# A change to a kernel

A Trainium2 kernel in Tile. Each change is traced through the code before it is run; then its result is given, and at the end why.

## The inputs

From the reference program:

~~~python
kernel_name = 'mk_decoder_postln_d1_seqx_r4_c090d8'
~~~

The reference program's inputs, by name, type and shape:

~~~text
x: float32 [4, 512, 512]
ctx_2048: float32 [4, 64, 512]
L0_attn_Wq: float32 [512, 512]
L0_attn_Wk: float32 [512, 512]
L0_attn_Wv: float32 [512, 512]
L0_attn_Wo: float32 [512, 512]
L0_xattn_ln_w: float32 [512]
L0_xattn_ln_b: float32 [512]
L0_xattn_wq: float32 [2048, 512]
L0_xattn_wq_scale: float32 []
L0_xattn_q_in_scale: float32 [512]
L0_xattn_wqx: float32 [2048, 512]
L0_xattn_wqx_scale: float32 []
L0_xattn_qx_in_scale: float32 [512]
L0_xattn_wk: float32 [1024, 512]
L0_xattn_wk_scale: float32 []
L0_xattn_k_in_scale: float32 [512]
L0_xattn_wv: float32 [1024, 512]
L0_xattn_wv_scale: float32 []
L0_xattn_v_in_scale: float32 [512]
L0_xattn_w_kv_x: float32 [2048, 512]
L0_xattn_qln_w: float32 [128]
L0_xattn_qln_b: float32 [128]
L0_xattn_kln_w: float32 [128]
L0_xattn_kln_b: float32 [128]
L0_xattn_qxln_w: float32 [128]
L0_xattn_qxln_b: float32 [128]
L0_xattn_kxln_w: float32 [128]
L0_xattn_kxln_b: float32 [128]
L0_xattn_wproj: float32 [512, 4096]
L0_xattn_proj_w_scale: float32 []
L0_xattn_proj_in_scale: float32 []
L0_xattn_proj_smooth: float32 [4096]
L0_ffn_w_gate_up: float32 [4096, 512]
L0_ffn_w_down: float32 [512, 2048]
~~~

## The kernel

This version passes the check below. Parts that the changes do not touch are left out, as marked.

~~~python
import math
from contextlib import ExitStack
import concourse.bass as bass
import concourse.tile as tile
from concourse import mybir
from concourse._compat import with_exitstack
from concourse.masks import make_identity
F32 = mybir.dt.float32
BF16 = mybir.dt.bfloat16
I32 = mybir.dt.int32
U16 = mybir.dt.uint16
F32R = mybir.dt.float32r
AF = mybir.ActivationFunctionType
ALU = mybir.AluOpType
AX = mybir.AxisListType
PSUM = bass.MemoryType.PSUM
P = 128
B, S, C = 4, 512, 512
SC = 64
NT = B * S // P
TPB = S // P
KC = C // P
G, HPG, D = 8, 2, 128
NH = G * HPG
# ... lines 25 to 27 left out
RND = 1.5 * 2.0**23
LN_W, LN_B = 0, 4
IN_SCALE = 8
SMOOTH = 24
QLN_W, QLN_B, QXLN_W, QXLN_B, KLN_W, KLN_B, KXLN_W, KXLN_B = range(56, 64)
NPAR = 64
# ... lines 34 to 53 left out
):
    nc = tc.nc
    sm_scale = 1.0 / math.sqrt(D)
    GP = G // 2
    nc.scalar.preload_act_table_set("natural_log_exp_and_others")
    def pool_in(stack, name, bufs, **kw):
        return stack.enter_context(tc.tile_pool(name=name, bufs=bufs, **kw))
    L, R = dict(side="left", reuse_waits="tile"), dict(side="right", reuse_waits="tile")
    const = pool_in(ctx, "const", 1)
    small = pool_in(ctx, "small", 6)
    xres = pool_in(ctx, "xres", 2 * TPB)
    keep = pool_in(ctx, "keep", 1, space=bass.MemoryType.DRAM)
    ident = const.tile([P, P], F32, name="ident")
# ... lines 67 to 69 left out
    x1d = [keep.tile([P, C], F32, name=f"x1d{t}", tag=f"x1d{t}") for t in range(NT)]
    x2d = [keep.tile([P, C], F32, name=f"x2d{t}", tag=f"x2d{t}") for t in range(NT)]
    def load_x(b, src, queue=nc.gpsimd):
        xb = [xres.tile([P, C], F32, name="x", tag="x") for _ in range(TPB)]
        for i in range(TPB):
            queue.dma_start(xb[i], src(b * TPB + i))
        return xb
    def rstd_of(var, scale=1.0):
        n = var.shape[1]
        y = small.tile([P, n], F32, name="rstd", tag=f"rstd{n}")
        nc.gpsimd.tensor_scalar(y, var, scale, EPS, ALU.mult, ALU.add)
        nc.gpsimd.tensor_tensor(y, y, nhalf[:, :n], ALU.pow)
        return y
    def layernorm(tiles, dsts):
        n = len(tiles)
        st = small.tile([P, n, 6], F32, name="ln_st", tag=f"ln_st{n}")
        mv = small.tile([P, n, 2], F32, name="ln_mv", tag=f"ln_mv{n}")
        for j in range(n):
            nc.vector.bn_stats(st[:, j, :], tiles[j])
            nc.vector.bn_aggr(mv[:, j, :], st[:, j, :])
        y = rstd_of(mv[:, :, 1])
        for j in range(n):
            nc.vector.tensor_scalar(
                dsts[j], tiles[j], mv[:, j, 0:1], y[:, j : j + 1], ALU.subtract, ALU.mult
            )
# ... lines 95 to 97 left out
    par_t = const.tile([P, NPAR], F32, name="par_t")
    scal_t = const.tile([P, 6], F32, name="scal_t")
    inv_t = const.tile([P, SMOOTH + 2 * NH - IN_SCALE], F32, name="inv_t")
    psc_t = const.tile([P, 1], F32, name="psc_t")
# ... lines 102 to 105 left out
    tinv_t = const.tile([P, 2], F32, name="tinv_t")
    rest_t = const.tile([P, 4 * G], F32, name="rest_t")
    flag_t = const.tile([P, 1], I32, name="flag_t")
    nrnd = const.tile([P, 1], F32, name="nrnd")
    nc.vector.memset(nrnd, -RND)
    ones = const.tile([P, P], F32, name="ones")
    nc.vector.memset(ones, 1.0)
    ident_h = const.tile([P, P], BF16, name="ident_h")
    nc.vector.tensor_copy(ident_h, ident)
    fqp = hat = hatk = lnp = quants = None
    def open_inputs(stack, right, n):
        nonlocal fqp, hat, hatk, lnp, quants
        fqp = pool_in(stack, "fqp", 1)
        hat = pool_in(stack, "hat", n)
        hatk = pool_in(stack, "hatk", 4) if n > 4 else hat
        lnp = pool_in(stack, "lnp", 4)
        quants = pool_in(right, "quants", 4, **R)
    inputs = ctx.enter_context(ExitStack())
# ... lines 124 to 130 stand in the diff
        nc.vector.tensor_scalar(y, y, 448.0, -448.0, ALU.min, ALU.max)
        nc.vector.tensor_scalar(m.bitcast(U16), y.bitcast(U16), 0x7F80, None, ALU.bitwise_and)
        nc.vector.tensor_scalar(m, m, 2.0**-6, 1.5 * 2.0**4, ALU.max, ALU.mult)
        nc.vector.tensor_tensor(y, y, m, ALU.add)
        nc.vector.tensor_tensor(dst, y, m, ALU.subtract)
    def quantise_steps(xb, ps_pool, tag):
        qa, xh, lns = {}, [], []
        def normalise():
            xh.extend(hat.tile([P, C], F32, name="xh", tag="hat") for _ in range(TPB))
            layernorm(xb, xh)
        def turn(c):
            pt = ps_pool.tile([P, 4, P], F32, name="pt", tag=tag)
            for i in range(TPB):
                nc.tensor.transpose(pt[:, i, :], xh[i][:, c * P : (c + 1) * P], ident)
            ln = lnp.tile([P, S], F32, name="lnT")
            nc.scalar.activation(
                ln, pt.rearrange("p i s -> p (i s)"), AF.Identity,
                scale=par_t[:, LN_W + c : LN_W + c + 1], bias=par_t[:, LN_B + c : LN_B + c + 1],
            )
            lns.append(ln)
        def quantise(w, c0):
            if c0 == 0:
                qa[w] = quants.tile([P, KC, S], F32R, name="qa", tag="qa")
            fp8_quant(
                qa[w][:, c0 : c0 + 2, :].rearrange("p c s -> p (c s)"),
                [(lns[c0 + j], inv_t[:, 4 * w + c0 + j : 4 * w + c0 + j + 1]) for j in range(2)], 2,
            )
        steps = [normalise]
        steps += [lambda c=c: turn(c) for c in range(KC)]
        steps += [lambda w=w, c=c: quantise(w, c) for w in (2, 3, 0, 1) for c in (0, 2)]
        return qa, steps
    wl_d = {
        (gp, w, c): keep.tile([P, 2, C], F32, name="wl_d", tag=f"wl{gp}_{w}_{c}")
        for gp in range(GP) for w in range(3) for c in range(KC)
    }
    wb_d = [keep.tile([P, 8, C], BF16, name="wb_d", tag=f"wb{gp}") for gp in range(GP)]
    kx_d = {(pr, g): keep.tile([P, P], F32, name="kx_d", tag=f"kx{pr}_{g}") for pr in range(2) for g in range(G)}
    vx_d = {(pr, g): keep.tile([P, D], F32, name="vx_d", tag=f"vx{pr}_{g}") for pr in range(2) for g in range(G)}
# ... lines 169 to 174 left out
    prep = pool_in(prep_stack, "prep", 2, **R)
# ... lines 176 to 191 left out
    def product(lhs, rhs, done, n=C):
        ps = psA.tile([P, C], F32, name="psA_", tag="psA")
# ... lines 194 to 196 left out
    class Feature:
        def __init__(self, b, *queue):
            self.b = b
            self.xb = load_x(b, lambda t: x[t * P : (t + 1) * P, :], *queue)
# ... lines 201 to 216 left out
        def turn(self, i):
            if i == 0:
                self.xT = act("xT")
            pt = psAt.tile([P, 4, P], F32, name="ptA", tag="ptA")
            transpose4(pt, self.xb[i], ident)
            nc.vector.tensor_copy(self.xT[:, :, i * P : (i + 1) * P], pt)
# ... lines 223 to 231 left out
        def scores(self):
            self.a = act("a1")
            def softmax(e, ps):
                nm = small.tile([P, 1], F32, name="nm")
                rs = small.tile([P, 1], F32, name="rsum")
# ... lines 237 to 245 left out
            for e in range(KC):
                product(
                    lambda c: w_q[:, c, e * P : (e + 1) * P], lambda c: self.h[:, c, :],
                    lambda ps: softmax(e, ps),
                )
                yield
        def output(self):
            for i in range(TPB):
                product(
                    lambda c: self.xT[:, c, i * P : (i + 1) * P], lambda c: self.z[:, c, :],
                    lambda ps: nc.vector.tensor_tensor(self.xb[i], ps, self.xb[i], ALU.add),
                )
                yield
            layernorm(self.xb, self.xb)
            for i in range(TPB):
                nc.sync.dma_start(x1d[self.b * TPB + i], self.xb[i])
    def split(dst, src, scale):
        nc.scalar.activation(dst[:, 0, :], src, AF.Copy, scale=scale)
        nc.vector.scalar_tensor_tensor(
            dst[:, 1, :], src, scale, dst[:, 0, :].bitcast(F32), ALU.mult, ALU.subtract
# ... lines 266 to 272 stand in the diff
        else:
            for j in range(2):
                src = wqkv[gs, :, c, K0 + j * D : K0 + (j + 1) * D]
                nc.sync.dma_start(r[:, 2 * j : 2 * j + 2, :], src.rearrange("g p n -> p g n"))
        yield
        m = 4 if w < 2 else 2
        mean = small.tile([P, m], F32, name="w_mean", tag=f"w_mean{m}")
        nc.vector.tensor_reduce(mean, r[:, :m, :], AX.X, ALU.add)
        nc.vector.scalar_tensor_tensor(
            r[:, :m, :], mean.unsqueeze(2).broadcast_to([P, m, D]), -1.0 / D, r[:, :m, :],
            ALU.mult, ALU.add,
        )
        d = prep.tile([P, 2, C], F32R, name="wd")
        for j, n, k in ((0, 4, w),) if w < 2 else ((0, 2, 2), (2, 2, 3)):
            split(
                d[:, :, j * D : (j + n) * D], r[:, j : j + n, :].rearrange("p h d -> p (h d)"),
                lsc_t[:, 4 * k + c : 4 * k + c + 1],
# ... lines 290 to 296 stand in the diff
        nc.scalar.copy(d, r)
        nc.sync.dma_start(wb_d[g // 2][:, 4 * (g % 2) + j, :], d)
        nc.gpsimd.tensor_tensor(r, r, d, ALU.subtract)
        nc.scalar.activation(r, r, AF.Abs, accum_out=rest_t[:, 4 * g + j : 4 * g + j + 1])
    wkv = []
    def load_context(g):
        wkv.append(prep.tile([P, KC, 2 * D], F32, name="wkv"))
        nc.gpsimd.dma_start(wkv[-1], wkvx[g])
    def prepare_context(g):
        w = wkv.pop(0)
        if g + 2 < G:
            load_context(g + 2)
        for pr in range(2):
            ps = psA.tile([P, C], F32, name="psA_", tag="psA")
            for c in range(KC):
                nc.tensor.matmul(
                    ps[:, : 2 * D], lhsT=ctT[pr][:, c, :], rhs=w[:, c, :],
                    start=(c == 0), stop=(c == KC - 1),
                )
            st = small.tile([P, 6], F32, name="kx_st")
            mv = small.tile([P, 2], F32, name="kx_mv")
            nc.vector.bn_stats(st, ps[:, :D])
            nc.vector.bn_aggr(mv, st)
            y = rstd_of(mv[:, 1:2])
            kv = prep.tile([P, 2, D], F32, name="kv", bufs=4)
            nc.vector.tensor_scalar(kv[:, 0, :], ps[:, :D], mv[:, 0:1], y, ALU.subtract, ALU.mult)
            nc.vector.tensor_copy(kv[:, 1, :], ps[:, D : 2 * D])
            nc.sync.dma_start(vx_d[pr, g], kv[:, 1, :])
            turned.append((pr, g, kv))
    def turn_context():
        pt = psAt.tile([P, 4, P], F32, name="ptA", tag="ptA")
        for j, (pr, g, kv) in enumerate(turned):
            nc.tensor.transpose(pt[:, j, :], kv[:, 0, :], ident)
        kT = prep.tile([P, 4, P], F32, name="kxT", bufs=1)
        n = len(turned)
        nc.scalar.activation(
            kT[:, :n, :], pt[:, :n, :], AF.Identity,
            scale=par_t[:, KXLN_W : KXLN_W + 1], bias=par_t[:, KXLN_B : KXLN_B + 1],
        )
        for j, (pr, g, kv) in enumerate(turned):
# ... lines 337 to 343 stand in the diff
    turned = []
    side_jobs = []
    for gp in range(GP):
        side_jobs += [lambda gp=gp, w=w, c=c: prepare_linear(gp, w, c) for w in (2, 0, 1) for c in range(KC)]
        side_jobs += [lambda g=2 * gp + j // 4, j=j % 4: prepare_proj(g, j) for j in range(8)]
    sums = [lambda j=j, i=i: ternary_mean(wgu, 8, j, i, 4 * j + i) for j in range(8) for i in range(4)]
    sums += [lambda j=j, i=i: ternary_mean(wdn, 4, j, i, 32 + 4 * j + i) for j in range(4) for i in range(4)]
    steps = []
    open_jobs = {0: [], 1: []}
    def advance(k, jobs, lag):
        begun = open_jobs[k]
        if jobs:
            begun.append(jobs.pop(0)())
            next(begun[-1])
        if len(begun) > lag or (begun and not jobs):
            for _ in begun.pop(0):
                pass
    done = [0]
    def run(part, extra=()):
        extra = list(extra)
        for _ in part:
            done[0] += 1
            if extra:
                extra.pop(0)()
            elif steps:
                steps.pop(0)()
            if done[0] > 8:
                advance(0, side_jobs, 3)
                if done[0] % 2:
                    advance(1, sums, 1)
        for f in extra:
            f()
    in_order = ctx.enter_context(ExitStack())
    in_order.enter_context(tc.manual_schedule(engines={mybir.EngineType.PE}))
    fa = [Feature(0, nc.sync)]
    w_vr = act("wv1")
    for w, src in ((w_vr, wv1), (w_k, wk1), (w_q, wq1)):
# ... lines 381 to 385 left out
    for pr in range(2):
# ... lines 387 to 392 left out
        pt = psAt.tile([P, 4, P], F32, name="ptA", tag="ptA")
# ... lines 394 to 402 left out
    for b in range(B):
        me, nxt = fa[b], fa[b + 1] if b + 1 < B else None
# ... lines 405 to 417 left out
        if b == 0:
            qa, quant = quantise_steps(me.xb, psAt, "ptA")
# ... lines 420 to 426 left out
        if b == 0:
            steps.extend(quant)
    for f in steps:
        f()
    while side_jobs or open_jobs[0]:
        advance(0, side_jobs, 3)
    while sums or open_jobs[1]:
        advance(1, sums, 1)
    for j, (lo, hi, count) in enumerate(((0, 32, 2 * F * C), (32, 48, F * C))):
        tot = small.tile([P, 1], F32, name="t_tot")
        nc.vector.tensor_reduce(tot, mag_t[:, lo:hi], AX.X, ALU.add)
        pm = psA.tile([P, C], F32, name="psA_", tag="psA")
        nc.tensor.matmul(pm[:, 0:1], lhsT=ones, rhs=tot, start=True, stop=True)
        nc.vector.tensor_scalar(tsc_t[:, j : j + 1], pm[:, 0:1], 1.0 / count, EPS, ALU.mult, ALU.max)
    nc.vector.reciprocal(tinv_t, tsc_t)
    tot = small.tile([P, 1], F32, name="t_tot")
    nc.vector.tensor_reduce(tot, rest_t, AX.X, ALU.add)
    pm = psA.tile([P, C], F32, name="psA_", tag="psA")
    nc.tensor.matmul(pm[:, 0:1], lhsT=ones, rhs=tot, start=True, stop=True)
# ... lines 446 to 456 stand in the diff
        prob = pool_in(stack, "prob", p, **L)
        probT = pool_in(stack, "probT", pt, **L)
# ... lines 459 to 493 stand in the diff
                nc.sync.dma_start(ws[c].bitcast(F32), wl_d[self.gp, w, c])
            return ws
        def linear(self, w, i):
            if i == 0:
                self.ws = self.load_linear(w)
                if w == 2:
                    self.qa = qas[self.b]
                    self.val = vals.tile([P, TPB, 2 * D], F32, name="val")
            ts = slice(i * P, (i + 1) * P)
            ps = ps_mm.tile([P, C], F32, name="pl", tag="mm")
            for a, at, n in ((2, 0, 256), (3, 256, 256)) if w == 2 else ((w, 0, C),):
                for c in range(KC):
                    for k in range(2):
                        nc.tensor.matmul(
                            ps[:, at : at + n], lhsT=self.qa[a][:, c, ts],
# ... lines 509 to 517 stand in the diff
                sc, bi = par_t[:, KLN_W : KLN_W + 1], par_t[:, KLN_B : KLN_B + 1]
            else:
                sc, bi = qp_t[:, 2 * w : 2 * w + 1], qp_t[:, 2 * w + 1 : 2 * w + 2]
# ... lines 521 to 545 stand in the diff
            pt = ps_t.tile([P, 4, P], F32, name="pt", tag="pt")
            transpose4(pt, p, ident)
            nc.scalar.copy(self.pT[:, :, i * P : (i + 1) * P], pt)
        def value(self, h):
            po = ps_mm.tile([P, S], F32, name="po", tag="mm")
            j = h // 2
            for c in range(TPB):
                nc.tensor.matmul(
# ... lines 554 to 702 stand in the diff
        if u + 1 < NU:
            units[u + 1] = Unit(u + 1)
        me = units[u]
# ... lines 706 to 734 stand in the diff
    def feed_forward():
        with ExitStack() as st:
            pool = lambda name, bufs, **kw: st.enter_context(tc.tile_pool(name=name, bufs=bufs, **kw))
            act = pool("act", 3, reuse_waits="tile")
            ps_h = pool("ps_h", 4, space=PSUM)
            ps_f = pool("ps_f", 3, space=PSUM)
            ps_d = pool("ps_d", 1, space=PSUM)
            def int8_rows(src, n, name, w_scale):
                sc = small.tile([P, 1], F32, name=f"{name}_sc")
                inv = small.tile([P, 1], F32, name=f"{name}_inv")
                ds = small.tile([P, 1], F32, name=f"{name}_ds")
                nc.vector.tensor_reduce(sc, src, AX.X, ALU.max, apply_absolute_value=True)
                nc.vector.tensor_scalar(sc, sc, EPS, 1.0 / 127.0, ALU.max, ALU.mult)
                nc.vector.reciprocal(inv, sc)
                nc.vector.tensor_tensor(ds, sc, w_scale, ALU.mult)
                xi = act.tile([P, n], BF16, name=f"{name}_i")
                r = src if n > C else act.tile([P, n], F32, name=f"{name}_r")
                for c in range(0, n, 2 * C):
                    cs = slice(c, min(c + 2 * C, n))
                    nc.gpsimd.tensor_scalar(r[:, cs], src[:, cs], inv, RND, ALU.mult, ALU.add)
                    nc.gpsimd.tensor_scalar(xi[:, cs], r[:, cs], 1.0, -RND, ALU.mult, ALU.add)
                return xi, ds
            class Token:
                def __init__(self, t):
                    self.t = t
                    self.x = xres.tile([P, C], F32, name="x", tag="x")
                    nc.sync.dma_start(self.x, x2d[t])
                    self.xi, self.ds = int8_rows(self.x, C, "xi", tsc_t[:, 0:1])
                def turn_in(self):
                    pt = ps_f.tile([P, 4, P], BF16, name="ptf")
# ... lines 765 to 783 left out
                def turn_mid(self, j):
                    pt = ps_f.tile([P, 4, P], BF16, name="ptf")
# ... lines 786 to 802 left out
            for t in range(NT + 2):
                me = toks[t] if t < NT else None
                back = toks[t - 2] if t >= 2 else None
                for j in range(4):
                    if me:
                        me.up(j)
# ... lines 809 to 811 left out
                        back.turn_mid(j)
                if t + 3 < NT:
                    toks.append(Token(t + 3))
                if back:
                    back.down()
    feed_forward()
    in_order.close()
    rest = nc.values_load(flag_t[0:1, 0:1], min_val=0, max_val=1)
    with tc.If(rest > 0):
        st = ExitStack()
# ... lines 822 to 852 stand in the diff
    import numpy as np
    def a(name):
        return np.asarray(i[name])
    def xa(name):
        return a("L0_xattn_" + name)
    def cols(v):
        return v.reshape(-1, P).T
    def heads(w, n):
        return w.reshape(G, n, KC, P).transpose(0, 3, 2, 1)
    cx = a("ctx_2048").reshape(2, 2, SC, KC, P).transpose(0, 4, 3, 1, 2)
    kvx = xa("w_kv_x").reshape(2, G * D, C)
    gu = a("L0_ffn_w_gate_up").reshape(2, 4, 512, KC, P).transpose(1, 0, 4, 3, 2)
    arrays = {
        "x": a("x").reshape(B * S, C),
# ... lines 867 to 871 left out
        "wqkv": np.concatenate(
            [heads(xa("wq"), HPG * D), heads(xa("wqx"), HPG * D), heads(xa("wk"), D), heads(xa("wv"), D)],
# ... lines 874 to 898 left out
def kernel(**inputs):
# ... lines 900 to 903 left out
    args = [
        nc.dram_tensor(name, v.shape, mybir.dt.from_np(v.dtype), kind="ExternalInput").ap()
        for name, v in arrays.items()
    ]
    args.append(nc.dram_tensor("out_0_dram", (B * S, C), F32, kind="ExternalOutput").ap())
# ... lines 909 to 912 left out
~~~

## The check

Each version is built for the chip and then run in the instruction-level simulator with its race detector on. The run must end, and the outputs must be finite and agree with the reference within bounds. A version can fail by a data race, a semaphore race, a deadlock, NaN or inf, wrong values, a read of memory that it has not written, or a refusal by the build. The simulator fills memory that was never written with NaN and refuses most reads of bytes that still belong to an earlier tile. Tile gives a tile its slot at its first write; tiles of one tag take their slots in the order in which the code first writes them, while other ready work may be reordered; a deadlock over slots is found when the kernel is built.

## Change 1, to the kernel above

~~~diff
--- before.py
+++ after.py
@@ -124,7 +124,7 @@
     right = ctx.enter_context(ExitStack())
     open_inputs(inputs, right, 8)
     def fp8_quant(dst, parts, n):
-        y = fqp.tile([P, n * S], BF16, name="fq_y", bufs=2)
+        y = fqp.tile([P, n * S], BF16, name="fq_y", bufs=4)
         m = fqp.tile([P, n * S], BF16, name="fq_m")
         for j, (src, inv) in enumerate(parts):
             nc.scalar.activation(y[:, j * S : (j + 1) * S], src, AF.Copy, scale=inv)
@@ -266,7 +266,7 @@
         )
     def prepare_linear(gp, w, c):
         gs = slice(2 * gp, 2 * gp + 2)
-        r = prep.tile([P, 4, D], F32, name="wr", bufs=7)
+        r = prep.tile([P, 4, D], F32, name="wr", bufs=6)
         if w < 2:
             src = wqkv[gs, :, c, QX0 * w : QX0 * w + 256].rearrange("g p n -> p g n")
             nc.sync.dma_start(r.rearrange("p (g h) d -> p g (h d)", g=2), src)
@@ -290,7 +290,7 @@
             )
         nc.sync.dma_start(wl_d[gp, w, c], d.bitcast(F32))
     def prepare_proj(g, j):
-        r = prep.tile([P, C], F32, name="wr", bufs=7)
+        r = prep.tile([P, C], F32, name="wr", bufs=6)
         nc.sync.dma_start(r, wproj[g, :, j, :])
         yield
         d = prep.tile([P, C], BF16, name="wb")
@@ -337,7 +337,7 @@
             nc.sync.dma_start(kx_d[pr, g], kT[:, j, :])
         turned.clear()
     def ternary_mean(w, n, j, i, at):
-        r = prep.tile([P, C], F32, name="wr", bufs=7)
+        r = prep.tile([P, C], F32, name="wr", bufs=6)
         nc.sync.dma_start(r, w[j, :, i * C : (i + 1) * C])
         yield
         nc.scalar.activation(r, r, AF.Abs, accum_out=mag_t[:, at : at + 1])
@@ -446,11 +446,11 @@
     nc.vector.tensor_scalar(flag_t, pm[:, 0:1], 0.0, None, ALU.not_equal)
     prep_stack.close()
     left.close()
-    wts = qkp = vals = prob = probT = cross = catq = wpp = ps_mm = ps_t = ps_s = None
+    wts = qkp = vals = prob = probT = cross = catq = wpp = raws = ps_mm = ps_t = ps_s = None
     turned_as = {0: ("qT", 5), 1: ("qxT", 4), 2: ("kT", 4)}
     parts = 1
-    def open_attention(stack, right, wl, v, p, pt, cq, wp):
-        nonlocal wts, qkp, vals, prob, probT, cross, catq, wpp, ps_mm, ps_t, ps_s
+    def open_attention(stack, right, wl, v, p, pt, cq, wp, raw):
+        nonlocal wts, qkp, vals, prob, probT, cross, catq, wpp, raws, ps_mm, ps_t, ps_s
         wts = pool_in(right, "wts", wl, **R)
         qkp = pool_in(stack, "qkp", 4, **L)
         vals = pool_in(stack, "vals", v, **L)
@@ -459,35 +459,82 @@
         cross = pool_in(stack, "cross", 2, **L)
         catq = pool_in(stack, "catq", cq, **L)
         wpp = pool_in(stack, "wpp", wp, **L)
+        if raw:
+            raws = pool_in(stack, "raws", 1, **L)
         ps_mm = pool_in(stack, "ps_mm", 4, space=PSUM)
         ps_t = pool_in(stack, "ps_t", 2, space=PSUM)
         ps_s = pool_in(stack, "ps_s", 2, space=PSUM)
     st = ExitStack()
-    open_attention(st, right, 8, 2, 4, 2, 6, 1)
-    def norm_heads(ps, n):
-        stt = small.tile([P, n, 3], F32, name="qk_st", tag=f"qk_st{n}")
-        for j in range(n // 2):
-            nc.vector.bn_stats(
-                stt[:, 2 * j : 2 * j + 2, :].rearrange("p a b -> p (a b)"),
-                ps[:, 2 * j * D : (2 * j + 2) * D].rearrange("p (h d) -> p d h", h=2),
+    open_attention(st, right, 8, 2, 4, 1, 6, 1, True)
+    class Later:
+        def __init__(self):
+            self.todo, self.slot = [], 0
+        def add(self, ready, due, cost, f):
+            at = sum(1 for e in self.todo if e[0] <= self.slot + due)
+            self.todo.insert(at, (self.slot + due, self.slot + ready, cost, f))
+        def run(self, room):
+            for e in list(self.todo):
+                due, ready, cost, f = e
+                if ready <= self.slot and (room > 0 or due <= self.slot):
+                    self.todo.remove(e)
+                    room -= cost
+                    f()
+    later = Later()
+    early = []
+    unscaled = []
+    fresh = []
+    def run_early():
+        while early:
+            early.pop(0)()
+    def statistics():
+        while fresh:
+            unit, w, i, ps = fresh.pop(0)
+            n = 2 if w == 2 else 4
+            stt = small.tile([P, n, 3], F32, name="qk_st", tag=f"qk_st{n}")
+            for j in range(n // 2):
+                nc.vector.bn_stats(
+                    stt[:, 2 * j : 2 * j + 2, :].rearrange("p a b -> p (a b)"),
+                    ps[:, 2 * j * D : (2 * j + 2) * D].rearrange("p (h d) -> p d h", h=2),
+                )
+            unscaled.append((unit, w, n, ps, rstd_of(stt[:, :, 2], 1.0 / D)))
+    def scale():
+        while unscaled:
+            unit, w, n, ps, y = unscaled.pop(0)
+            xn = (hat if n == 4 else hatk).tile([P, n, D], F32, name="xn", tag="hat")
+            nc.vector.tensor_tensor(
+                xn, ps[:, : n * D].rearrange("p (h d) -> p h d", h=n),
+                y.unsqueeze(2).broadcast_to([P, n, D]), ALU.mult,
             )
-        y = rstd_of(stt[:, :, 2], 1.0 / D)
-        xn = (hat if n == 4 else hatk).tile([P, n, D], F32, name="xn", tag="hat")
-        nc.vector.tensor_tensor(
-            xn, ps[:, : n * D].rearrange("p (h d) -> p h d", h=n),
-            y.unsqueeze(2).broadcast_to([P, n, D]), ALU.mult,
-        )
-        return xn
+            unit.xn[w].append(xn)
+    def flush():
+        statistics()
+        scale()
+        while early or later.todo:
+            run_early()
+            later.run(0)
+            later.slot += 1
     def head_inv(col):
         at = SMOOTH - IN_SCALE + col
         return inv_t[:, at : at + 1]
+    def round_later(y, dst, due):
+        n = y.shape[1]
+        m = fqp.tile([P, n], BF16, name="fq_m")
+        add = later.add
+        add(0, due + 1, 0.4, lambda: nc.vector.tensor_scalar(y, y, 448.0, -448.0, ALU.min, ALU.max))
+        add(0, due + 1, 0.4, lambda: nc.vector.tensor_scalar(
+            m.bitcast(U16), y.bitcast(U16), 0x7F80, None, ALU.bitwise_and))
+        add(0, due + 1, 0.4, lambda: nc.vector.tensor_scalar(
+            m, m, 2.0**-6, 1.5 * 2.0**4, ALU.max, ALU.mult))
+        add(0, due + 1, 0.7, lambda: nc.vector.tensor_tensor(y, y, m, ALU.add))
+        add(0, due + 1, 0.9, lambda: nc.vector.tensor_tensor(dst, y, m, ALU.subtract))
     class Unit:
         def __init__(self, u):
             self.b, self.gp = divmod(u, GP)
             self.xn = {0: [], 1: [], 2: []}
             self.qT, self.qxT, self.kT = [], [], []
-            self.cq = {0: [], 1: []}
-            self.vx = {}
+            self.cq = {}
+            self.half = {}
+            self.kx, self.vx = {}, {}
         def load_linear(self, w):
             ws = [wts.tile([P, 2, C], F32R, name="wl", tag="wl") for _ in range(KC)]
             for c in range(KC):
@@ -509,9 +556,9 @@
                             rhs=self.ws[c][:, k, at : at + n],
                             start=(c == 0 and k == 0), stop=(c == KC - 1 and k == 1),
                         )
-            self.xn[w].append(norm_heads(ps, 2 if w == 2 else 4))
+            fresh.append((self, w, i, ps))
             if w == 2:
-                nc.scalar.copy(self.val[:, i, :], ps[:, 2 * D :])
+                early.append(lambda: nc.scalar.copy(self.val[:, i, :], ps[:, 2 * D :]))
         def turn(self, w, j):
             dst, (name, n) = (self.qT, self.qxT, self.kT)[w], turned_as[w]
             if w == 2:
@@ -521,25 +568,28 @@
             pt = ps_t.tile([P, 4, P], F32, name="pt", tag="pt")
             for i in range(TPB):
                 nc.tensor.transpose(pt[:, i, :], self.xn[w][i][:, j, :], ident)
-            t = qkp.tile([P, S], F32, name=name, tag=name, bufs=n)
-            nc.scalar.activation(
-                t, pt.rearrange("p i s -> p (i s)"), AF.Identity, scale=sc, bias=bi
-            )
-            dst.append(t)
+            def copy():
+                t = qkp.tile([P, S], F32, name=name, tag=name, bufs=n)
+                nc.scalar.activation(
+                    t, pt.rearrange("p i s -> p (i s)"), AF.Identity, scale=sc, bias=bi
+                )
+                dst.append(t)
+            early.append(copy)
         def score(self, h, i):
-            ps = ps_s.tile([P, S], F32, name="ps", tag="pt")
+            self.ps = ps_s.tile([P, S], F32, name="ps", tag="pt")
             nc.tensor.matmul(
-                ps, lhsT=self.qT[h][:, i * P : (i + 1) * P], rhs=self.kT[h // 2],
+                self.ps, lhsT=self.qT[h][:, i * P : (i + 1) * P], rhs=self.kT[h // 2],
                 start=True, stop=True,
             )
-            p = prob.tile([P, S], F32, name="p", tag="p")
-            nm = small.tile([P, 1], F32, name="nm")
-            rs = small.tile([P, 1], F32, name="rsum")
-            nc.vector.tensor_reduce(nm, ps, AX.X, ALU.max, negate=True)
-            nc.scalar.activation(p, ps, AF.Exp, bias=nm, accum_out=rs)
-            nc.vector.reciprocal(rs, rs)
-            nc.gpsimd.tensor_scalar(p, p, rs, 1.0, ALU.mult, ALU.mult)
-            self.p = p
+            self.nm = small.tile([P, 1], F32, name="nm")
+            nc.vector.tensor_reduce(self.nm, self.ps, AX.X, ALU.max, negate=True)
+        def exponents(self):
+            self.p = prob.tile([P, S], F32, name="p", tag="p")
+            self.rs = small.tile([P, 1], F32, name="rsum")
+            nc.scalar.activation(self.p, self.ps, AF.Exp, bias=self.nm, accum_out=self.rs)
+        def quotients(self):
+            nc.vector.reciprocal(self.rs, self.rs)
+            nc.gpsimd.tensor_scalar(self.p, self.p, self.rs, 1.0, ALU.mult, ALU.mult)
         def turn_score(self, i, p):
             if i == 0:
                 self.pT = probT.tile([P, TPB, S], F32, name="pT")
@@ -554,149 +604,238 @@
                     po, lhsT=self.val[:, c, j * D : (j + 1) * D], rhs=self.pT[:, c, :],
                     start=(c == 0), stop=(c == TPB - 1),
                 )
-            self.finish(j, po, (2 * self.gp + j) * HPG + h % 2)
-        def finish(self, j, po, col):
-            heads = self.half
-            heads.append((po, head_inv(col)))
-            if len(heads) == 2:
+            early.append(lambda: self.finish(0, j, h % 2, po))
+        def finish(self, half, j, h, po):
+            if h == 0:
+                self.half[half] = fqp.tile([P, 2 * S], BF16, name="fq_y", bufs=4)
+            y = self.half[half]
+            inv = head_inv(half * NH + (2 * self.gp + j) * HPG + h)
+            nc.scalar.activation(y[:, h * S : (h + 1) * S], po, AF.Copy, scale=inv)
+            if h == 1:
                 q = catq.tile([P, 2, S], BF16 if parts == 1 else F32R, name="cq")
-                fp8_quant(q.rearrange("p h s -> p (h s)"), heads, 2)
-                heads.clear()
-                self.cq[j].append((col // NH, q))
-        half = []
-        def context_scores(self, j):
+                round_later(y, q.rearrange("p h s -> p (h s)"), 1)
+                self.cq[j, half] = q
+        def load_context(self, j):
             g = 2 * self.gp + j
             pr, bh = self.b // 2, (self.b % 2) * SC
-            kxT = cross.tile([P, SC], F32, name="kxT")
-            nc.sync.dma_start(kxT, kx_d[pr, g][:, bh : bh + SC])
-            vx = self.vx[j] = cross.tile([P, D], F32, name="vx")
+            self.kx[j] = cross.tile([P, SC], F32, name="kxT")
+            nc.sync.dma_start(self.kx[j], kx_d[pr, g][:, bh : bh + SC])
+            self.vx[j] = cross.tile([P, D], F32, name="vx")
             for h in range(HPG):
-                nc.sync.dma_start(vx[h * SC : (h + 1) * SC, :], vx_d[pr, g][bh : bh + SC, :])
+                nc.sync.dma_start(self.vx[j][h * SC : (h + 1) * SC, :], vx_d[pr, g][bh : bh + SC, :])
+        def context_scores(self, j):
             ps = ps_s.tile([P, TPB, HPG, SC], F32, name="psx", tag="pt")
             for i in range(TPB):
                 for h in range(HPG):
                     nc.tensor.matmul(
-                        ps[:, i, h, :], lhsT=self.qxT[2 * j + h][:, i * P : (i + 1) * P], rhs=kxT,
-                        start=True, stop=True,
+                        ps[:, i, h, :], lhsT=self.qxT[2 * j + h][:, i * P : (i + 1) * P],
+                        rhs=self.kx[j], start=True, stop=True,
                     )
             mx = small.tile([P, TPB * HPG], F32, name="mx")
             rs = small.tile([P, TPB * HPG], F32, name="rsx")
-            p3 = prob.tile([P, TPB * HPG, SC], F32, name="p3", tag="p")
             ps3 = ps.rearrange("p i h t -> p (i h) t")
-            nc.vector.tensor_reduce(mx, ps3, AX.X, ALU.max)
-            nc.vector.tensor_tensor(
-                p3, ps3, mx.unsqueeze(2).broadcast_to([P, TPB * HPG, SC]), ALU.subtract
-            )
-            nc.scalar.activation(p3, p3, AF.Exp)
-            nc.vector.tensor_reduce(rs, p3, AX.X, ALU.add)
-            nc.vector.reciprocal(rs, rs)
-            nc.gpsimd.tensor_tensor(
-                p3, p3, rs.unsqueeze(2).broadcast_to([P, TPB * HPG, SC]), ALU.mult
-            )
-            self.p3 = p3
+            wide = lambda t: t.unsqueeze(2).broadcast_to([P, TPB * HPG, SC])
+            def exponents():
+                p3 = self.p3 = prob.tile([P, TPB * HPG, SC], F32, name="p3", tag="p3", bufs=1)
+                nc.vector.tensor_tensor(p3, ps3, wide(mx), ALU.subtract)
+                nc.scalar.activation(p3, p3, AF.Exp)
+            def quotients():
+                nc.vector.reciprocal(rs, rs)
+                nc.gpsimd.tensor_tensor(self.p3, self.p3, wide(rs), ALU.mult)
+            later.add(1, 1, 0.7, lambda: nc.vector.tensor_reduce(mx, ps3, AX.X, ALU.max))
+            later.add(1, 1, 0.7, exponents)
+            later.add(2, 2, 0.7, lambda: nc.vector.tensor_reduce(rs, self.p3, AX.X, ALU.add))
+            later.add(2, 2, 0.2, quotients)
         def context_turn(self):
             pt = ps_t.tile([P, 4, P], F32, name="pt", tag="pt")
             transpose4(pt, self.p3.rearrange("p a t -> p (a t)"), ident)
-            self.pxT = cross.tile([P, S], F32, name="pxT", bufs=1)
-            nc.scalar.copy(self.pxT, pt.rearrange("p i s -> p (i s)"))
+            def copy():
+                self.pxT = cross.tile([P, S], F32, name="pxT", bufs=1)
+                nc.scalar.copy(self.pxT, pt.rearrange("p i s -> p (i s)"))
+            early.append(copy)
         def context_values(self, j):
-            heads = self.half
-            self.half = []
             for h in range(HPG):
                 po = ps_mm.tile([P, S], F32, name="po", tag="mm")
                 hs = slice(h * SC, (h + 1) * SC)
                 nc.tensor.matmul(po, lhsT=self.vx[j][hs, :], rhs=self.pxT[hs, :], start=True, stop=True)
-                self.finish(j, po, NH + (2 * self.gp + j) * HPG + h)
-            self.half = heads
-        def load_out(self, js=(0, 1)):
+                early.append(lambda h=h, po=po: self.finish(1, j, h, po))
+        def load_out(self, pairs=()):
             if parts == 1:
                 wb = wpp.tile([P, 8, C], BF16, name="wb", tag="wp")
                 nc.sync.dma_start(wb, wb_d[self.gp])
                 self.wp = [(wb[:, k, :],) for k in range(8)]
                 return
             self.wp = [None] * 8
-            for k in (4 * j + i for j in js for i in range(4)):
+            for k in (4 * j + 2 * half + h for j, half in pairs for h in range(HPG)):
                 r = wpp.tile([P, C], F32, name="wr", tag="wr", bufs=1)
                 nc.sync.dma_start(r, wproj[2 * self.gp + k // 4, :, k % 4, :])
                 w = wpp.tile([P, 2, C], F32R, name="wp", tag="wp")
                 nc.scalar.copy(w[:, 0, :], r)
                 nc.vector.tensor_tensor(w[:, 1, :], r, w[:, 0, :].bitcast(F32), ALU.subtract)
                 self.wp[k] = w[:, 0, :], w[:, 1, :]
-        def out(self, i, js=(0, 1)):
-            pp = ps_mm.tile([P, C], F32, name="pp", tag="mm")
+        def out(self, i, pairs, first=True, last=True):
+            if first:
+                self.pp[i] = ps_mm.tile([P, C], F32, name="pp", tag="mm")
+            pp = self.pp[i]
             terms = [
-                (q[:, h, i * P : (i + 1) * P], w)
-                for j in js for half, q in self.cq[j] for h in range(HPG)
-                for w in self.wp[4 * j + 2 * half + h]
+                (self.cq[j, half][:, h, i * P : (i + 1) * P], w)
+                for j, half in pairs for h in range(HPG) for w in self.wp[4 * j + 2 * half + h]
             ]
             for n, (q, w) in enumerate(terms):
-                nc.tensor.matmul(pp, lhsT=q, rhs=w, start=(n == 0), stop=(n == len(terms) - 1))
-            xi = xbs[self.b][i]
-            nc.vector.scalar_tensor_tensor(xi, pp, psc_t, xi, ALU.mult, ALU.add)
-            if i == TPB - 1 and 1 in js and self.gp == GP - 1:
-                layernorm(xbs[self.b], xbs[self.b])
-                for t in range(TPB):
-                    nc.sync.dma_start(x2d[self.b * TPB + t], xbs[self.b][t])
+                nc.tensor.matmul(
+                    pp, lhsT=q, rhs=w, start=(first and n == 0), stop=(last and n == len(terms) - 1)
+                )
+            if not last:
+                return
+            done = self.gp == GP - 1 and pairs[-1] == (1, 0)
+            xb = xbs[self.b]
+            if i == 0 and done:
+                self.ln = [small.tile([P, TPB, k], F32, name=f"x_ln{k}", tag=f"x_ln{k}") for k in (6, 2)]
+            def add():
+                nc.vector.scalar_tensor_tensor(xb[i], pp, psc_t, xb[i], ALU.mult, ALU.add)
+                if done:
+                    later.add(0, 2, 0.9, lambda: ln_statistics(xb[i], i, *self.ln))
+                if done and i == TPB - 1:
+                    later.add(0, 2, 0.0, lambda: ln_apply(self.ln[1], xb, xb, store))
+            def store(t):
+                nc.sync.dma_start(x2d[self.b * TPB + t], xb[t])
+            later.add(1, 1, 0.8, add)
+    def ln_statistics(t, i, st6, mv):
+        nc.vector.bn_stats(st6[:, i, :], t)
+        nc.vector.bn_aggr(mv[:, i, :], st6[:, i, :])
+    def ln_apply(mv, src, dst, then):
+        y = rstd_of(mv[:, :, 1])
+        def apply(t):
+            nc.vector.tensor_scalar(
+                dst[t], src[t], mv[:, t, 0:1], y[:, t : t + 1], ALU.subtract, ALU.mult
+            )
+            then(t)
+        for t in range(TPB):
+            later.add(1, 3, 0.6, lambda t=t: apply(t))
+    PAIRS = (0, 0), (0, 1), (1, 1), (1, 0)
+    class Inputs:
+        def __init__(self, b):
+            xb = xbs[b] = load_x(b, lambda t: x1d[t], nc.sync)
+            self.qa = qas[b] = {}
+            self.lns = [None] * KC
+            self.xh = xh = [hat.tile([P, C], F32, name="xh", tag="hat") for _ in range(TPB)]
+            ln = [small.tile([P, TPB, k], F32, name=f"x_ln{k}", tag=f"x_ln{k}") for k in (6, 2)]
+            for i in range(TPB):
+                later.add(1, 2, 0.9, lambda i=i: ln_statistics(xb[i], i, *ln))
+            later.add(1, 2, 0.0, lambda: ln_apply(ln[1], xb, xh, lambda t: None))
+        def turn(self, c):
+            pt = ps_t.tile([P, 4, P], F32, name="pt", tag="pt")
+            for i in range(TPB):
+                nc.tensor.transpose(pt[:, i, :], self.xh[i][:, c * P : (c + 1) * P], ident)
+            def copy():
+                ln = self.lns[c] = lnp.tile([P, S], F32, name="lnT")
+                nc.scalar.activation(
+                    ln, pt.rearrange("p i s -> p (i s)"), AF.Identity,
+                    scale=par_t[:, LN_W + c : LN_W + c + 1], bias=par_t[:, LN_B + c : LN_B + c + 1],
+                )
+            early.append(copy)
+        def quantise(self, w, c0):
+            def begin():
+                if c0 == 0:
+                    self.qa[w] = quants.tile([P, KC, S], F32R, name="qa", tag="qa")
+                y = fqp.tile([P, 2 * S], BF16, name="fq_y", bufs=4)
+                for j in range(2):
+                    col = 4 * w + c0 + j
+                    nc.scalar.activation(
+                        y[:, j * S : (j + 1) * S], self.lns[c0 + j], AF.Copy,
+                        scale=inv_t[:, col : col + 1],
+                    )
+                round_later(y, self.qa[w][:, c0 : c0 + 2, :].rearrange("p c s -> p (c s)"), 1)
+            early.append(begin)
     gu, dn = [], []
-    def start_ffn_weights():
-        wf = pool_in(ctx, "wf", 1, **R)
-        raws = pool_in(right, "raws", 2, **R)
-        for dst, src, n, k in ((gu, wgu, 8, 0), (dn, wdn, 4, 1)):
-            for j in range(n):
-                r = raws.tile([P, 4 * C], F32, name="raw")
-                nc.sync.dma_start(r, src[j])
-                t = wf.tile([P, 4 * C], BF16, name=f"tern{k}_{j}", tag=f"tern{k}_{j}")
-                nc.vector.tensor_scalar(r, r, tinv_t[:, k : k + 1], 1.0, ALU.mult, ALU.min)
-                nc.vector.tensor_scalar(r, r, -1.0, RND, ALU.max, ALU.add)
-                nc.scalar.activation(t, r, AF.Identity, bias=nrnd)
-                dst.append(t)
+    ternary = [(wgu, j, 0) for j in range(8)] + [(wdn, j, 1) for j in range(4)]
+    tern_d = [keep.tile([P, 4 * C], BF16, name="tern_d", tag=f"tern{k}") for k in range(12)]
+    def prepare_ternary(k, half):
+        src, j, mean = ternary[k]
+        cols = slice(half * 2 * C, (half + 1) * 2 * C)
+        r = raws.tile([P, 2 * C], F32, name="raw")
+        nc.sync.dma_start(r, src[j][:, cols])
+        def last():
+            nc.vector.tensor_scalar(r, r, -1.0, RND, ALU.max, ALU.add)
+            early.append(finish)
+        def finish():
+            t = raws.tile([P, 2 * C], BF16, name="tern")
+            nc.scalar.activation(t, r, AF.Identity, bias=nrnd)
+            nc.sync.dma_start(tern_d[k][:, cols], t)
+        later.add(3, 5, 0.7, lambda: nc.vector.tensor_scalar(
+            r, r, tinv_t[:, mean : mean + 1], 1.0, ALU.mult, ALU.min))
+        later.add(4, 6, 0.7, last)
     NU = B * GP
     xbs = {0: load_x(0, lambda t: x1d[t])}
     qas = {0: qa}
     units = {0: Unit(0)}
-    for w in (2, 0, 1):
-        for i in range(TPB):
-            units[0].linear(w, i)
-        if w == 0:
-            for v, n in ((2, 2), (0, 3)):
-                for j in range(n):
-                    units[0].turn(v, j)
+    inputs_of = {}
+    in_slots = ExitStack()
+    in_slots.enter_context(tc.manual_schedule(engines={
+        mybir.EngineType.DVE, mybir.EngineType.Activation, mybir.EngineType.Pool}))
+    def warm(*pieces):
+        run_early()
+        scale()
+        for f, *a in pieces:
+            f(*a)
+        statistics()
+        later.run(1)
+        later.slot += 1
+    me = units[0]
+    for i in range(TPB):
+        warm((me.linear, 2, i))
+    for i in range(TPB):
+        warm((me.linear, 0, i))
+    for i, (w, j) in enumerate(((2, 0), (2, 1), (0, 0), (0, 1))):
+        warm((me.linear, 1, i), (me.turn, w, j))
+    warm((me.turn, 0, 2))
     def plan(u):
         me, last, nxt = units[u], units.get(u - 1), units.get(u + 1)
         pl = {s: [] for s in range(16)}
         def add(s, f, *a):
             pl[s].append(lambda: f(*a))
-        if last:
-            add(1, last.load_out)
-            for s, i in ((5, 0), (7, 1), (9, 2), (11, 3)):
-                add(s, last.out, i)
-        for j, (a, t, v) in enumerate(((4, 6, 8), (12, 13, 15))):
-            add(a, me.context_scores, j)
-            add(t, me.context_turn)
-            add(v, me.context_values, j)
         if nxt:
-            for s, w, i in (
-                (0, 2, 0), (1, 2, 1), (3, 2, 2), (5, 2, 3), (7, 0, 0), (8, 0, 1), (9, 0, 2),
-                (11, 0, 3), (12, 1, 0), (13, 1, 1), (13, 1, 2), (15, 1, 3),
-            ):
+            for s, w, i in LINEARS:
                 add(s, nxt.linear, w, i)
         add(0, me.turn, 0, 3)
         for j in range(4):
             add(1 + j, me.turn, 1, j)
         if nxt:
-            for s, w, j in ((8, 2, 0), (9, 2, 1), (13, 0, 0), (14, 0, 1), (15, 0, 2)):
+            for s, w, j in TURNS:
                 add(s, nxt.turn, w, j)
-        if me.gp == GP - 2 and me.b + 1 < B:
-            xbs[me.b + 1] = load_x(me.b + 1, lambda t: x1d[t])
-            qas[me.b + 1], steps = quantise_steps(xbs[me.b + 1], ps_t, "pt")
-            for s, f in zip((1, 5, 6, 7, 8, 8, 9, 10, 11, 12, 13), steps):
-                add(s, f)
-            late.extend(steps[11:])
-        elif late:
-            add(1, late.pop(0))
-            add(2, late.pop(0))
+        for j, (l, a, t, v) in enumerate(CONTEXT):
+            add(l, me.load_context, j)
+            add(a, me.context_scores, j)
+            add(t, me.context_turn)
+            add(v, me.context_values, j)
+        if last:
+            add(1, last.load_out)
+            last.pp = {}
+            for i, s in enumerate(OUT):
+                add(s, last.out, i, PAIRS)
+        if 2 <= u < 14:
+            add(0, prepare_ternary, u - 2, 0)
+            add(8, prepare_ternary, u - 2, 1)
+        b = me.b + 1
+        if me.gp == GP - 2 and b < B:
+            add(0, lambda: inputs_of.update({b: Inputs(b)}))
+            for c in range(KC):
+                add(5 + c, lambda c=c: inputs_of[b].turn(c))
+            quants_at = ((8, 2, 0), (9, 2, 2), (10, 3, 0), (12, 3, 2), (13, 0, 0), (14, 0, 2))
+        elif me.gp == GP - 1 and b < B:
+            quants_at = ((1, 1, 0), (3, 1, 2))
+        else:
+            quants_at = ()
+        for s, w, c in quants_at:
+            add(s, lambda w=w, c=c: inputs_of[b].quantise(w, c))
         return pl
-    late = []
+    LINEARS = (
+        (0, 2, 0), (1, 2, 1), (3, 2, 2), (5, 2, 3), (7, 0, 0), (8, 0, 1), (9, 0, 2), (11, 0, 3),
+        (12, 1, 0), (13, 1, 1), (13, 1, 2), (15, 1, 3),
+    )
+    TURNS = (9, 2, 0), (10, 2, 1), (13, 0, 0), (14, 0, 1), (15, 0, 2)
+    CONTEXT = (1, 4, 8, 9), (6, 8, 12, 13)
+    OUT = 5, 7, 9, 11
     scored = []
     heads = []
     for u in range(NU):
@@ -706,29 +845,58 @@
         pl = plan(u)
         for s in range(16):
             h, i = divmod(s, TPB)
+            run_early()
             me.score(h, i)
-            scored.append((me, i, me.p))
+            scale()
             if i == 2 and heads:
+                me.exponents()
                 m, k = heads.pop(0)
                 m.value(k)
+            if len(scored) == 2:
+                m, *k = scored.pop(0)
+                m.turn_score(*k)
+            if i != 2 or u + h == 0:
+                me.exponents()
+            scored.append((me, i, me.p))
             if i == TPB - 1:
                 heads.append((me, h))
-            if len(scored) > 2:
-                m, *k = scored.pop(0)
-                m.turn_score(*k)
             for f in pl[s]:
                 f()
+            later.run(0.9)
+            me.quotients()
+            statistics()
+            later.run(0.9)
+            later.slot += 1
             if u == NU - 1 and s == 0:
                 right.close()
                 right = ctx.enter_context(ExitStack())
-                start_ffn_weights()
+                wf = pool_in(ctx, "wf", 1, **R)
+                for k in range(12):
+                    t = wf.tile([P, 4 * C], BF16, name=f"tern_{k}", tag=f"tern_{k}")
+                    nc.sync.dma_start(t, tern_d[k])
+                    (gu if k < 8 else dn).append(t)
     me = units[NU - 1]
+    me.pp = {}
+    me.load_out()
+    run_early()
     for m, *k in scored:
         m.turn_score(*k)
-    me.load_out()
+    later.run(9)
     me.value(3)
+    for i in range(3):
+        me.out(i, PAIRS[:3], True, False)
+    later.slot += 1
+    for _ in range(3):
+        run_early()
+        later.run(9)
+        later.slot += 1
     for i in range(TPB):
-        me.out(i)
+        if i == 3:
+            me.out(i, PAIRS)
+        else:
+            me.out(i, PAIRS[3:], False, True)
+    flush()
+    in_slots.close()
     right.close()
     st.close()
     inputs.close()
@@ -822,31 +990,48 @@
         parts = 2
         turned_as = {0: ("qT", 4), 1: ("qxT", 4), 2: ("kT", 2)}
         open_inputs(st, st, 4)
-        open_attention(st, st, 4, 1, 2, 1, 2, 4)
+        open_attention(st, st, 4, 1, 2, 1, 2, 2, False)
         for b in range(B):
-            xbs[b] = load_x(b, lambda t: x1d[t])
-            qas[b], steps = quantise_steps(xbs[b], ps_t, "pt")
-            for f in steps:
-                f()
+            new = Inputs(b)
+            flush()
+            for c in range(KC):
+                new.turn(c)
+                flush()
+            for w in range(4):
+                for c in (0, 2):
+                    new.quantise(w, c)
+                    flush()
             for gp in range(GP):
                 me = Unit(b * GP + gp)
+                me.pp = {}
                 for w in (2, 0, 1):
                     for i in range(TPB):
                         me.linear(w, i)
+                        flush()
                     for j in range(2 if w == 2 else 4):
                         me.turn(w, j)
+                        flush()
                 for j in range(2):
                     for h in (2 * j, 2 * j + 1):
                         for i in range(TPB):
                             me.score(h, i)
+                            me.exponents()
+                            me.quotients()
                             me.turn_score(i, me.p)
                         me.value(h)
+                        flush()
+                    me.load_context(j)
                     me.context_scores(j)
+                    flush()
                     me.context_turn()
+                    flush()
                     me.context_values(j)
-                    me.load_out((j,))
-                    for i in range(TPB):
-                        me.out(i, (j,))
+                    flush()
+                    for half in (1, 0):
+                        me.load_out(((j, half),))
+                        for i in range(TPB):
+                            me.out(i, ((j, half),))
+                            flush()
         st.close()
         feed_forward()
 def _layout(i):
~~~

### Trace

1. The diff, hunk by hunk.
- `fq_y` goes from 2 to 4 buffers.
- `wr` in `prep` goes from 7 to 6, at its three uses.
- `open_attention` gains `raws` (1 buffer), and the main call has probT at 1 instead of 2.
- `Later`, `early`, `unscaled` and `fresh` defer DVE, ACT and Pool work. `round_later` puts five DVE steps on `later`, with `fq_m` in one slot.
- `Unit`: `turn`, `finish`, `context_*` and `out` hand their PSUM reads to later slots. `p3` gets its own tag with 1 buffer, and `cq` becomes a dict of tiles.
- New `Inputs`, `ln_statistics`, `ln_apply` and `prepare_ternary` (DRAM tiles `tern_d`).
- The main loop runs under `manual_schedule` for DVE, Activation and Pool, with new plan tables.
- The tail and the fallback branch are rewritten around `flush`.

2. `wr` with 6 buffers. `advance(0, side_jobs, 3)` holds at most 4 jobs begun and `advance(1, sums, 1)` at most 2. That is 6 tiles, which 6 slots hold. Closed.

3. One probT slot. Can the next head's `pT` overwrite one still to be read? Head h has its `turn_score` calls at slots 4h+2 to 4h+5, and `m.value(k)` at slot 4h+6. In that slot the code issues `m.value(k)` before the `turn_score` that starts the next `pT`. PE is in code order, so the last read precedes the next head's transposes. Closed.

4. `exponents` once per slot. At i == 2 with `heads` non-empty it runs before `value`; otherwise `if i != 2 or u + h == 0` runs it. `heads` is empty at i == 2 only for u=0, h=0. One call per slot, so `me.p` is fresh at `scored.append`. Closed.

5. `fq_m` has one slot. Each `round_later` adds its items with due = slot+2, and `add` inserts after equal dues. All have ready 0, so rounds run first in, first out, and each m is finished before the next is written. Closed.

6. `fq_y`, 4 slots, in a gp=2 unit. Opened at slot 7 (head pair), 9 (quantise), 10 (context and quantise): four live. Slot 11 opens a fifth on ACT. The slot-9 tile is due at 11, so the first `later.run(0.9)` of slot 11 finishes it, ahead of `me.quotients()`, which would wait on ACT. At slot 15 the fifth waits for the slot-13 tile, due 15, in the same manner. With slots taken from whatever is free, no cycle.

7. PSUM. ps_mm, slot 13: two linears plus two context values make 4 tiles; slot 12's linear is drained by `scale` in slot 13, ahead of the statistics. ps_s: the context tile of slot 4 is read by items due 5, before score 6 needs its bank. ps_t, slot 8: one immediate copy, then context turn and input turn, whose copies lead the next slot. No cycle found.

8. hat, 8 slots. xn[1] lives until the turn at slot 4; `xh` is applied in slots 3 and 4, after xn[0] leaves at slot 0; the next xn[0] comes at slot 8. 4+4 each time. Closed.

9. Names read through deferred closures. `qT[0..2]` are copied by slot 0's `run_early`; `qxT[0..1]` by slot 3, read at 4; `pxT` is copied in slot 9's `run_early`, before `context_values`; `lns[0..1]` by slot 7, read at 9. All are set before use.

10. Is every `cq` tile written before `last.out` reads it? `OUT = 5, 7, 9, 11`, and `out` reads `self.cq[j, half]` for all of PAIRS, including (1, 0). Its maker is value(3), at slot 2 of the following unit; `finish` runs in slot 3's `run_early`. It calls `round_later(y, ..., 1)`, which adds five items with due 3+2 = 5 and costs 0.4, 0.4, 0.4, 0.7, 0.9. Only the fifth, `tensor_tensor(dst, y, m, ALU.subtract)`, writes the `cq` tile. In slot 5, `for f in pl[s]` comes before `later.run(0.9)`. The due date alone therefore comes too late; the fifth item has to fit in the room of slots 3 and 4, four runs of 0.9.

11. An ordinary unit (gp 0 or 1, u ≥ 2). Slot 3: the ternary item (ready 3, due 5, 0.7) leaves 0.2, then op1. Second run: op2, op3, op4. Slot 4, first run: op5. Written before slot 5.

12. Unit u=2 (b=0, gp=2=GP-2, b+1=1<4). Slot 0 builds `Inputs(1)`: four statistics (ready 1, due 2, 0.9) and `ln_apply` (due 2), besides the ternary items.
- Slot 1: each run takes one statistics item, leaving room 0.
- Slot 2, first run: the third by room, the fourth by due date, then `ln_apply`, which adds four applies with ready 3, due 5, cost 0.6.
- List at slot 3: ternary (5), apply 0-3 (5), then op1-op5 (5, inserted after equal dues), then whatever is due 6.
- Slot 3, run 1: ternary leaves 0.2, apply0 leaves -0.4. Run 2: apply1 leaves 0.3, apply2 leaves -0.3.
- Slot 4, run 1: apply3 leaves 0.3, op1 leaves -0.1. Run 2: op2 leaves 0.5, op3 leaves 0.1, op4 leaves -0.6. op5 is not due (5 > 4) and there is no room.
- Slot 5: the plan calls `units[1].out(0, PAIRS)`, with `lhsT=self.cq[1, 0][:, h, 0:128]`. op5 is issued only by the `later.run` after it.

13. Could anything else have written that tile? `q = catq.tile(...)` is only named in `finish`; the subtract is its sole writer. Could the scheduler place the write first? Dependencies follow code order: the matmul precedes the write, so the later write can only be ordered behind that read. PE and DVE are both under manual order besides. The read meets a tile with no write, and no slot given at a first write. Units 6 and 10 repeat the count.

14. Remaining places, briefly. The tail runs `later.run(9)` several times before `PAIRS[3:]`, and the fallback flushes between steps; neither shows this gap. qa: the last gp=2 quantise begins at slot 15, due slot 1, and its reader `linear(0, ...)` is at slot 7. Closed.

15. Forecast: one fault stands, independent of timing since it lies in the order in which the code issues. The projection of unit 1 reads `cq[1, 0]` before its only write, so a read of never-written memory is expected; a refusal by the builder at that same read is the next likeliest form.

Verdict before the run: it reads memory that it has not written, or goes out of bounds (chance of passing: 8 in 100).

### Result

The version deadlocked.

~~~text
DeadlockException: Deadlock detected!
Tile raw_4783 (needed by I-4784, InstDMACopy from kernel.py::757) is waiting for a slot of tag 'raw' (without tag= or offset=, a tile's tag is its name) of pool 'raws' (bufs=1); all of that tag's slots are held by raw_4372.
Tile wb_4440 (needed by I-4441, InstDMACopy from kernel.py::665) is waiting for a slot of tag 'wp' of pool 'wpp' (bufs=1); all of that tag's slots are held by wb_3679.
Tile x_7564 (needed by I-7568, InstDMACopy from kernel.py::75) is waiting for a slot of tag 'x' (without tag= or offset=, a tile's tag is its name) of pool 'xres' (bufs=8); all of that tag's slots are held by x_2599, x_2600, x_2601, x_2602, x_4374, x_4375, x_4376, x_4377.
Tile kxT_4435 (needed by I-4436, InstDMACopy from kernel.py::622) is waiting for a slot of tag 'kxT' (without tag= or offset=, a tile's tag is its name) of pool 'cross' (bufs=2); all of that tag's slots are held by kxT_3674, kxT_3881.
Tile vx_4437 (needed by I-4438, InstDMACopy from kernel.py::625) is waiting for a slot of tag 'vx' (without tag= or offset=, a tile's tag is its name) of pool 'cross' (bufs=2); all of that tag's slots are held by vx_3676, vx_3883.
Tile val_3604 (needed by I-3634, InstTensorCopy from kernel.py::561) is waiting for a slot of tag 'val' (without tag= or offset=, a tile's tag is its name) of pool 'vals' (bufs=2); all of that tag's slots are held by val_2617, val_2920.
Tile wl_4152 (needed by I-4156, InstDMACopy from kernel.py::541) is waiting for a slot of tag 'wl' (without tag= or offset=, a tile's tag is its name) of pool 'wts' (bufs=8); all of that tag's slots are held by wl_3596, wl_3597, wl_3598, wl_3599, wl_3907, wl_3908, wl_3909, wl_3910.
Tile pt_3669 (needed by I-3670, InstMatmult from kernel.py::570) is waiting for a slot of tag 'pt' (without tag= or offset=, a tile's tag is its name) of pool 'ps_t' (bufs=2); all of that tag's slots are held by pt_3622, pt_3643.
[cut]
~~~

## Trying a fix

The message, which is cut, has `val_3604` waiting while both `vals` slots are held by `val_2617` and `val_2920`, the tiles of units 0 and 1. During unit 1, `(0, 2, 0)` in `LINEARS` queues unit 2's first `val` copy for slot 1's `run_early`. Unit 0's tile is last read by `value(3)` in slot 2, which needs `pT` copied by slot 1's `turn_score`. The new manual Activation order puts that copy behind the waiting one: a cycle. `pt_3622` and `pt_3643` hang on it. A repair must issue the `val` copy after `value(3)`; a third `val` would cost 4 KiB per partition. Apart from this, step 12's early read of `cq[1, 0]` stands: due in slot 5, read there before `later.run`.

~~~diff
--- before.py
+++ after.py
@@ -831,10 +831,10 @@
         return pl
     LINEARS = (
-        (0, 2, 0), (1, 2, 1), (3, 2, 2), (5, 2, 3), (7, 0, 0), (8, 0, 1), (9, 0, 2), (11, 0, 3),
+        (2, 2, 0), (3, 2, 1), (4, 2, 2), (5, 2, 3), (7, 0, 0), (8, 0, 1), (9, 0, 2), (11, 0, 3),
         (12, 1, 0), (13, 1, 1), (13, 1, 2), (15, 1, 3),
     )
     TURNS = (9, 2, 0), (10, 2, 1), (13, 0, 0), (14, 0, 1), (15, 0, 2)
     CONTEXT = (1, 4, 8, 9), (6, 8, 12, 13)
-    OUT = 5, 7, 9, 11
+    OUT = 6, 7, 9, 11
     scored = []
     heads = []
~~~

The first `val` copy now comes in slot 3, after `value(3)` in slot 2, and the first `out` in slot 6, after the rounding due in slot 5. In code order `ps_mm` peaks at four tiles, in slots 9 and 13; `hat`, `fq_y` and `catq` also fit. Queries and keys still finish before their turns. The remaining risk is a fault that the deadlock hid, in left-out lines or the fallback branch; a pass is likely. Chance of passing: 80 in 100.

The patched version passed the check.

The pass shows that the two edits together suffice. By the code, the edit to `LINEARS` breaks the cycle and the edit to `OUT` removes the early read; neither was tested alone, and the patched version was not run on a chip. They give up only an earlier place for three value and key projections and one output projection. "A repair must issue the `val` copy after `value(3)`" is too strong: a place behind slot 1's `pT` copy, or more slots, also breaks the cycle.

## Why change 1 failed

Under a manual order, an instruction that waits for a slot holds back everything behind it on its engine, so the old tile's last reader must not need that later work. This follows from the code and from Tile's slot at first write. Before the change only PE was in manual order: ACT could copy `pT` first. `fp8_quant` then also wrote each `cq` tile directly, in code order before `out`.

On a chip. The build stops while the instructions are being ordered, so no program exists and nothing reaches a chip.

The trace in hindsight. No step visited the slots of `vals`. Step 3 had the dates needed: the last `turn_score` of head 3 at slot 4h+5 = 17 and `value(3)` at slot 18, that is slots 1 and 2 of the next unit. It asked only about `pT`. Setting `early.append(lambda: nc.scalar.copy(self.val[:, i, :], ...))` beside the 2 slots and `mybir.EngineType.Activation` in the manual order would have shown the cycle. Step 9 checked that names were set, not that a first write could get its slot.

Steps 10 to 13 recount the order correctly, but that fault lies a unit later than the cycle, and no run showed its outcome. Step 15 counted one fault where two stood, and ranked this one first, although the build stopped on the deadlock.

To carry over. When a change puts another engine under manual order, or moves work on such an engine, take each slotted tile whose first write that engine makes. Check that the last use of the tile whose slot it needs does not depend, directly or through other engines, on work standing later on the same engine. Count slots as tiles live at that first write, not as tiles per unit.
